# Query masking moves from the Scalar engine to GpSimd per unit; three positional-convolution taps move to the Scalar engine; Scalar slot order is rearranged

A Trainium2 kernel in raw Bass, reviewed for correctness before it was run.

## The reference

~~~python
import numpy as np
import jax
import jax.numpy as jnp
def _softmax(x, axis=-1):
    return jax.nn.softmax(x, axis=axis)
def _gelu(x):
    return jax.nn.gelu(x, approximate=True)
def _silu(x):
    return jax.nn.silu(x)
def _sigmoid(x):
    return jax.nn.sigmoid(x)
def _layernorm(x, axis=-1, eps=1e-05):
    m = jnp.mean(x, axis=axis, keepdims=True)
    v = jnp.var(x, axis=axis, keepdims=True)
    return (x - m) / jnp.sqrt(v + eps)
def _scatter_add(tgt, idx, src, axis=0):
    return tgt.at[idx].add(src)
def _segment_sum(src, seg, n):
    return jax.ops.segment_sum(src, seg, n)
kernel_name = 'mk_metaformer_d1_conv_nchw128_r2_715e45'
def setup_inputs(seed: int=0):
    np.random.seed(seed)
    _w = jnp.asarray
    def _rec_inputs():
        import jax
        import jax.numpy as jnp
        _gk = jax.random.key(seed)
        x = -9.26e-05 + 0.9999 * jax.random.normal(jax.random.fold_in(_gk, 1), (8, 64, 96, 96), jnp.float32)
        return x
    x = _rec_inputs()
    def _L0_conv_setup():
        import jax, jax.numpy as jnp
        import numpy as np
        SP = 4
        HEADS = 8
        SHIFTS = (0, 2)
        def _rel_pos_index(sp):
            coords = np.stack(np.meshgrid(np.arange(sp), np.arange(sp), indexing='ij'))
            coords = coords.reshape(2, -1)
            rel = coords[:, :, None] - coords[:, None, :]
            rel = rel.transpose(1, 2, 0).astype(np.int64)
            rel[..., 0] += sp - 1
            rel[..., 1] += sp - 1
            rel[..., 0] *= 2 * sp - 1
            return rel.sum(-1)
        def _window_attend(xh, qkv_w, lepe_w, bias, sp, heads, scale):
            B, c, H, W = xh.shape
            hd = c // heads
            h, w = (H // sp, W // sp)
            qkv = jnp.einsum('oi,bihw->bohw', qkv_w, xh)
            q, k, v = jnp.split(qkv, 3, axis=1)
            lepe = jax.lax.conv_general_dilated(v, lepe_w, (1, 1), 'SAME', feature_group_count=c)
            def part(t):
                t = t.reshape(B, hd, heads, h, sp, w, sp)
                t = t.transpose(0, 3, 5, 2, 4, 6, 1)
                return t.reshape(B * h * w, heads, sp * sp, hd)
            q, k, v, lepe = map(part, (q, k, v, lepe))
            attn = jnp.einsum('nhqc,nhkc->nhqk', q * scale, k) + bias[None]
            attn = jax.nn.softmax(attn, axis=-1)
            out = jnp.einsum('nhqk,nhkc->nhqc', attn, v) + lepe
            out = out.reshape(B, h, w, heads, sp, sp, hd)
            out = out.transpose(0, 6, 3, 1, 4, 2, 5).reshape(B, c, H, W)
            return out
        key = jax.random.key(seed)
        k1, k2, k3, k4 = jax.random.split(key, 4)
        x = jax.random.normal(k1, (8, 64, 96, 96), dtype=jnp.float32)
        qkv_w = jax.random.normal(k2, (96, 32), dtype=jnp.float32) * 0.05
        lepe_w = jax.random.normal(k3, (32, 1, 3, 3), dtype=jnp.float32) * 0.05
        bias_table = jax.random.normal(k4, (49, 8), dtype=jnp.float32) * 0.02
        return {'x': x, 'qkv_w': qkv_w, 'lepe_w': lepe_w, 'bias_table': bias_table}
    _L0_conv_all = _L0_conv_setup()
    _L0_conv_in = {k: v for k, v in _L0_conv_all.items() if k in ('qkv_w', 'lepe_w', 'bias_table')}
    del _L0_conv_all
    def _L0_ffn_setup():
        import jax, jax.numpy as jnp
        import numpy as np
        B, N, D, C, E, K = (8, 4096, 64, 64, 8, 2)
        key = jax.random.key(seed)
        k0, k1, k2 = jax.random.split(key, 3)
        x = jax.random.normal(k0, (B, N, D), dtype=jnp.float32)
        router_w = jax.random.normal(k1, (D, E), dtype=jnp.float32) * 0.05
        router_b = jnp.zeros((E,), dtype=jnp.float32)
        expert_w = jax.random.normal(k2, (E, D, C), dtype=jnp.float32) * (1.0 / np.sqrt(D))
        expert_b = jnp.zeros((E, C), dtype=jnp.float32)
        return {'x': x, 'router_w': router_w, 'router_b': router_b, 'expert_w': expert_w, 'expert_b': expert_b}
    _L0_ffn_all = _L0_ffn_setup()
    _L0_ffn_in = {k: v for k, v in _L0_ffn_all.items() if k in ('router_w', 'router_b', 'expert_w', 'expert_b')}
    del _L0_ffn_all
    return {'x': x, 'L0_conv_qkv_w': _L0_conv_in['qkv_w'], 'L0_conv_lepe_w': _L0_conv_in['lepe_w'], 'L0_conv_bias_table': _L0_conv_in['bias_table'], 'L0_ffn_router_w': _L0_ffn_in['router_w'], 'L0_ffn_router_b': _L0_ffn_in['router_b'], 'L0_ffn_expert_w': _L0_ffn_in['expert_w'], 'L0_ffn_expert_b': _L0_ffn_in['expert_b']}
def reference(x, L0_conv_qkv_w, L0_conv_lepe_w, L0_conv_bias_table, L0_ffn_router_w, L0_ffn_router_b, L0_ffn_expert_w, L0_ffn_expert_b):
    import jax
    import jax.numpy as jnp
    def _L0_conv_ref(x, qkv_w, lepe_w, bias_table):
        import jax, jax.numpy as jnp
        import numpy as np
        SP = 4
        HEADS = 8
        SHIFTS = (0, 2)
        def _rel_pos_index(sp):
            coords = np.stack(np.meshgrid(np.arange(sp), np.arange(sp), indexing='ij'))
            coords = coords.reshape(2, -1)
            rel = coords[:, :, None] - coords[:, None, :]
            rel = rel.transpose(1, 2, 0).astype(np.int64)
            rel[..., 0] += sp - 1
            rel[..., 1] += sp - 1
            rel[..., 0] *= 2 * sp - 1
            return rel.sum(-1)
        def _window_attend(xh, qkv_w, lepe_w, bias, sp, heads, scale):
            B, c, H, W = xh.shape
            hd = c // heads
            h, w = (H // sp, W // sp)
            qkv = jnp.einsum('oi,bihw->bohw', qkv_w, xh)
            q, k, v = jnp.split(qkv, 3, axis=1)
            lepe = jax.lax.conv_general_dilated(v, lepe_w, (1, 1), 'SAME', feature_group_count=c)
            def part(t):
                t = t.reshape(B, hd, heads, h, sp, w, sp)
                t = t.transpose(0, 3, 5, 2, 4, 6, 1)
                return t.reshape(B * h * w, heads, sp * sp, hd)
            q, k, v, lepe = map(part, (q, k, v, lepe))
            attn = jnp.einsum('nhqc,nhkc->nhqk', q * scale, k) + bias[None]
            attn = jax.nn.softmax(attn, axis=-1)
            out = jnp.einsum('nhqk,nhkc->nhqc', attn, v) + lepe
            out = out.reshape(B, h, w, heads, sp, sp, hd)
            out = out.transpose(0, 6, 3, 1, 4, 2, 5).reshape(B, c, H, W)
            return out
        B, C, H, W = x.shape
        c = C // 2
        hd = c // HEADS
        scale = hd ** (-0.5)
        idx = _rel_pos_index(SP)
        bias = bias_table[idx.reshape(-1)].reshape(SP * SP, SP * SP, HEADS)
        bias = bias.transpose(2, 0, 1)
        results = []
        for s in SHIFTS:
            xs = jnp.roll(x, (-s, -s), axis=(1, 2)) if s > 0 else x
            halves = (xs[:, :c], xs[:, c:])
            outs = [_window_attend(xh, qkv_w, lepe_w, bias, SP, HEADS, scale) for xh in halves]
            if s > 0:
                outs = [jnp.roll(o, (s, s), axis=(1, 2)) for o in outs]
            results.append(jnp.concatenate(outs, axis=1))
        return results[0] + results[1]
    def _L0_ffn_ref(x, router_w, router_b, expert_w, expert_b):
        import jax, jax.numpy as jnp
        import numpy as np
        B, N, D, C, E, K = (8, 4096, 64, 64, 8, 2)
        router_probs = jax.nn.softmax(x @ router_w + router_b, axis=-1)
        top_p, top_i = jax.lax.top_k(router_probs, K)
        top_p = top_p / jnp.sum(top_p, axis=-1, keepdims=True)
        expert_out = jnp.einsum('bnd,edc->bnec', x, expert_w) + expert_b
        gathered = jnp.take_along_axis(expert_out, top_i[..., None], axis=2)
        return jnp.einsum('bnk,bnkc->bnc', top_p, gathered)
    def _gn(v, G=32, eps=1e-05):
        B_, C_, H_, W_ = v.shape
        g = v.reshape(B_, G, C_ // G, H_, W_)
        m = jnp.mean(g, axis=(2, 3, 4), keepdims=True)
        s = jnp.var(g, axis=(2, 3, 4), keepdims=True)
        return ((g - m) / jnp.sqrt(s + eps)).reshape(v.shape)
    def _ln_c(v, eps=1e-06):
        m = jnp.mean(v, axis=1, keepdims=True)
        s = jnp.var(v, axis=1, keepdims=True)
        return (v - m) / jnp.sqrt(s + eps)
    def _ln_t(v, eps=1e-05):
        m = jnp.mean(v, axis=-1, keepdims=True)
        s = jnp.var(v, axis=-1, keepdims=True)
        return (v - m) / jnp.sqrt(s + eps)
    def _to_tokens(v):
        B_, C_, H_, W_ = v.shape
        return v.reshape(B_, C_, H_ * W_).transpose(0, 2, 1)
    def _from_tokens(t, like):
        B_, C_, H_, W_ = like.shape
        return t.transpose(0, 2, 1).reshape(B_, C_, H_, W_)
    x = x + _L0_conv_ref(_ln_c(x), L0_conv_qkv_w, L0_conv_lepe_w, L0_conv_bias_table)
    t = _to_tokens(x)
    t = t + _L0_ffn_ref(_ln_t(t), L0_ffn_router_w, L0_ffn_router_b, L0_ffn_expert_w, L0_ffn_expert_b)
    x = _from_tokens(t, x)
    return x
_drawn_inputs = setup_inputs
def setup_inputs(seed=0):
    import zlib
    import numpy as np
    out = dict(_drawn_inputs(seed))
    spreads = {'L0_ffn_router_b': (0.0, 0.1), 'L0_ffn_expert_b': (0.0, 0.1)}
    factors = {'L0_conv_bias_table': 2.965}
    for name, (base, spread) in spreads.items():
        noise = np.random.default_rng([zlib.crc32(name.encode()), seed]).standard_normal(out[name].shape)
        drawn = base * np.exp(spread * noise) if base else spread * noise
        out[name] = jnp.asarray(drawn.astype(out[name].dtype))
    for name, factor in factors.items():
        out[name] = (out[name] * factor).astype(out[name].dtype)
    return out
~~~

## The kernel before

This version passed the check below.

Parts that the change does not touch are left out, as marked.

~~~python
from contextlib import ExitStack
import numpy as np
import concourse.bass as bass
from concourse import mybir
FP32 = mybir.dt.float32
BF16 = mybir.dt.bfloat16
ALU = mybir.AluOpType
ACT = mybir.ActivationFunctionType
AX = mybir.AxisListType
B, C, H, W = 8, 64, 96, 96
CH = C // 2
HEADS, HD = 8, 4
SP = 4
TOK = SP * SP
E = 8
ROLL = 2
STRIPS = H // SP
SPX = SP * W
WIN = W // SP
UW = 8
UNITS = WIN // UW
UPX = UW * TOK
KEYS = 4 * TOK
UK = UW * KEYS
PADW = W + 2
TSLOT = 2 * UNITS
TBLK = SPX // 128
GE = 2 * E
N_UNIT, N_STRIP, N_TILE = B * STRIPS * UNITS, B * STRIPS, B * STRIPS // 2
IMT = STRIPS // 2
LN1_EPS, LN2_EPS = 1e-6, 1e-5
POOL_TAPS_AT, DVE_TAPS_AT = (2, 2, 1), (1, 1, 2)
POOL_TAPS, DVE_TAPS = sum(POOL_TAPS_AT), sum(DVE_TAPS_AT)
LAG = dict(
    centre=0, variance=1, value=2, query_key=3,
    place_bias=5, score=6, shift=7, total=8, mask_v=8, turn_p=9, turn_v=9, product=10, pick=11,
    mask_q=4, copy_v=6, pool_taps=7, taps=10, add_taps=13,
    store_z=13, load_tile=24, tile_sum=27, tile_variance=28, router=29, logits=30, gates=31,
    gap_exp=33, turn_gates=34, experts=35, tile_out=39)
PERIOD = 2 * TSLOT
DEPTH = LAG["tile_out"]
HEAD = -(-DEPTH // PERIOD) * PERIOD
EXPERT_AT = {(0, 0): 0, (0, 1): 1, (1, 0): 2, (1, 1): 3, (2, 0): 4, (2, 1): 5, (3, 0): 6, (3, 1): 7}
class Slot:
    def __init__(self, number, turn=None):
        self.n, self.turn = number, turn
    def _item(self, lag, span, total):
        at = self.n - LAG[lag]
        if self.turn is None and not 0 <= at // span < total:
            return None
        k = at // span
        return (k if self.turn is None else self.turn * (PERIOD // span) + k), k
    def unit(self, lag):
        return self._item(lag, 1, N_UNIT)
    def strip(self, lag):
        return self._item(lag, UNITS, N_STRIP) if (self.n - LAG[lag]) % UNITS == 0 else None
    def in_strip(self, lag):
        got = self._item(lag, UNITS, N_STRIP)
        return got and (*got, (self.n - LAG[lag]) % UNITS)
    def tile(self, lag):
        return self._item(lag, TSLOT, N_TILE) if (self.n - LAG[lag]) % TSLOT == 0 else None
    def in_tile(self, lag):
        got = self._item(lag, TSLOT, N_TILE)
        return got and (*got, (self.n - LAG[lag]) % TSLOT)
    def later(self, residue, least):
        assert self.turn is None or residue >= least
        return residue >= least
# ... lines 68 to 78 left out
def _constants():
# ... lines 80 to 84 left out
    parts = {
# ... lines 86 to 95 left out
        "rank": np.tile(E - np.arange(E), (128, 1)),
# ... lines 97 to 104 left out
CONST_AT, CONSTS = _constants()
def metaformer_block(nc, x, qkv_w, lepe_w, bias_table, router_w, router_b, expert_w, expert_b, consts, out):
    ctx = ExitStack()
    with ctx:
        def sb(name, shape, dt=FP32):
            return ctx.enter_context(nc.sbuf_tensor(name, shape, dt))
        def sem(name):
            return ctx.enter_context(nc.semaphore(name))
        def sems(name):
            return [sem(name + "0"), sem(name + "1")]
        z = nc.dram_tensor("z", [2, B, C, H, W], FP32, kind="Internal").ap()
        const_sb = sb("const_sb", [128, CONSTS.shape[1]])
        def const(name, rows=128):
            at, n = CONST_AT[name]
            return const_sb[0:rows, at:at + n]
# ... lines 120 to 133 left out
        xs = sb("xs", [128, 4, SPX])
        vpad = sb("vpad", [128, (H + 2) * PADW])
        sq = sb("sq", [128, 2, SPX])
        rstd = sb("rstd", [128, 2, SPX])
        q_sb = sb("q_sb", [128, 2, SPX])
        v_sb = sb("v_sb", [128, 2, SPX])
        qx = sb("qx", [128, 2, WIN, 128])
        kx = sb("kx", [128, 2, WIN, KEYS])
        vx = sb("vx", [128, 2, UW, 128])
        vt = sb("vt", [128, 2, UW, 128])
        prob = sb("prob", [128, 4, UK])
        probT = sb("probT", [128, 2, UW, KEYS])
        row_max = sb("row_max", [128, 2, UW * 4])
        row_sum = sb("row_sum", [128, 2, UW * 4])
        row_inv = sb("row_inv", [128, 2, UW * 4])
        att = sb("att", [128, 2, SPX])
        tap_sb = sb("tap_sb", [128, 2, SPX])
        lepe_p = sb("lepe_p", [128, 2, SPX])
        lepe = sb("lepe", [128, 2, SPX])
        fin = sb("fin", [128, 2, SPX])
        xt = sb("xt", [128, 2, SPX])
        z0t = sb("z0t", [128, 2, SPX])
        z2t = sb("z2t", [128, 2, SPX])
# ... lines 157 to 168 left out
        banks = [ctx.enter_context(nc.psum_tensor(f"bank{n}", [128, 512], FP32)) for n in range(8)]
        bank_s, bank_o, bank_t, bank_p, bank_g, bank_f = banks[0:2], banks[2], banks[3], banks[4:6], banks[6], banks[7]
        bias_loaded, const_loaded, const_made, const_step = (
            sem("bias_loaded"), sem("const_loaded"), sem("const_made"), sem("const_step"))
        weights_cleared = sem("weights_cleared")
        x_loaded = sems("x_loaded")
        xc_made, xc_saved, sq_made, var_made = sem("xc_made"), sem("xc_saved"), sem("sq_made"), sem("var_made")
        ln_made, rstd_made, xn_made = sem("ln_made"), sem("rstd_made"), sem("xn_made")
        v_made, v_saved, q_made, k_made = sem("v_made"), sem("v_saved"), sem("q_made"), sem("k_made")
        q_saved, kx_made, v_copied = sem("q_saved"), sem("kx_made"), sem("v_copied")
        qx_made, vx_made = sem("qx_made"), sem("vx_made")
        bias_turned, bias_made, bias_placed = sem("bias_turned"), sem("bias_made"), sem("bias_placed")
        score_made, max_made, shifted = sem("score_made"), sem("max_made"), sem("shifted")
        exp_made, sum_made, inv_made, prob_made = sem("exp_made"), sem("sum_made"), sem("inv_made"), sem("prob_made")
        probT_made, vT_made, vt_saved = sem("probT_made"), sem("vT_made"), sem("vt_saved")
        pv_made, picked = sem("pv_made"), sem("picked")
        pool_tap, pool_lepe_made, lepe_step, fin_step, fin_made = (
            sem("pool_tap"), sem("pool_lepe_made"), sem("lepe_step"), sem("fin_step"), sem("fin_made"))
        z_stored, tile_loaded, out_stored = sems("z_stored"), sems("tile_loaded"), sems("out_stored")
        y_step, y_made = sem("y_step"), sem("y_made")
        fc_made, fc_saved, fsq_made, fvar_made = sem("fc_made"), sem("fc_saved"), sem("fsq_made"), sem("fvar_made")
        fln_made, frstd_made, yn_made = sem("fln_made"), sem("frstd_made"), sem("yn_made")
        logitT_made, logitT_saved, logit_made = sem("logitT_made"), sem("logitT_saved"), sem("logit_made")
        logit_saved, gap_made, gap_exp, gate_step = (
            sem("logit_saved"), sem("gap_made"), sem("gap_exp"), sem("gate_step"))
        gates_made, gateT_made, gateT_saved = sem("gates_made"), sem("gateT_made"), sem("gateT_saved")
        gate_spread, gx_made, expert_made, y_out_made = (
            sem("gate_spread"), sem("gx_made"), sem("expert_made"), sem("y_out_made"))
        passed = sem("passed")
        def wait_alone(eng, signal, count):
            eng.wait_ge(signal, count)
# ... lines 200 to 202 left out
        def by_window(flat):
            return flat.rearrange("p (n r w) -> p n r w", r=SP, w=SP)
        def vrows(k, dr, dw):
            return vpad[:, bass.ds((k % STRIPS) * (SP * PADW) + (dr + 1) * PADW, SP * PADW)].rearrange(
                "p (r w) -> p r w", w=PADW)[:, :, dw + 1:dw + 1 + W]
# ... lines 208 to 211 left out
        LOGITS_AT = UW * 32
        MM = nc.tensor.matmul
        N_CONST_MADE = 6
        N_WEIGHT_DMAS = 1 + 3 + 8 + 2 + 12 + 4 + 6
        X_DMAS, Z_DMAS, TILE_DMAS = 5, 7, 7
        block = ctx.enter_context(nc.Block())
        @block.sync
        def _(sp):
            sp.dma_start(const_sb[:, :], consts).then_inc(const_loaded, 16)
            with nc.allow_non_contiguous_dma("small weights, once"):
                tab = bias_table.rearrange("(a b) h -> a (b h)", a=2 * SP - 1)
                for rj in range(SP):
                    for wj in range(SP):
                        j = rj * SP + wj
                        sp.dma_start(bias_all[j:j + 1, :, :].rearrange("p (r w) h -> p r (w h)", r=SP),
                                     tab[SP - 1 - rj:2 * SP - 1 - rj, (SP - 1 - wj) * HEADS:(2 * SP - 1 - wj) * HEADS]
                                     .unsqueeze(0)).then_inc(bias_loaded, 16)
                sp.wait_ge(bias_loaded, 16 * TOK)
                for k in range(1, 4):
                    sp.dma_start(bias_all[k * TOK:(k + 1) * TOK, :, :], bias_all[0:TOK, :, :]).then_inc(const_loaded, 16)
                taps = lepe_w.rearrange("(q m y) o r w -> m q y (o r w)", m=2, y=2)
                for b in range(2):
                    for g in range(4):
                        at = b * 64 + g * 16
                        sp.dma_start(lepe_sb[at:at + 16, :], taps[b, 0:8]).then_inc(const_loaded, 16)
                for half in range(2):
                    sp.dma_start(router_bias[half * E:(half + 1) * E, :],
# ... lines 239 to 269 left out
            def slot(s):
# ... lines 271 to 277 left out
                if st := s.strip("store_z"):
                    k, r = st
                    wait_alone(sp, fin_made, k + 1)
                    here = bass.ds((k % STRIPS) * SPX, SPX)
                    def put(roll, m, q0, q1, part):
# ... lines 283 to 291 left out
                if ti := s.tile("load_tile"):
# ... lines 293 to 314 left out
                if ti := s.tile("tile_out"):
# ... lines 316 to 326 left out
        def _(pool):
            G = nc.gpsimd
            for buf in (wqkv[:, :, :].rearrange("p a b -> p (a b)"), router_sb[:, :],
                        expert_sb[:, :, :].rearrange("p a b -> p (a b)"), ebias_sb[:, :]):
                G.memset(buf, 0.0).then_inc(const_step, 1)
            pool.wait_ge(const_step, 4)
            pool.sem_inc(weights_cleared, 1)
            pool.wait_ge(const_loaded, 16 * N_WEIGHT_DMAS)
            def spread(dst, src, mask):
                shape = [128, UW, 8, TOK]
                return G.tensor_tensor(dst.rearrange("p n (k i) -> p n k i", i=TOK),
                                       src.rearrange("p (n i) -> p n i", i=TOK).unsqueeze(2).broadcast_to(shape),
                                       mask.unsqueeze(1).unsqueeze(3).broadcast_to(shape), ALU.mult)
            def slot(s):
                if u := s.unit("mask_v"):
                    n, r = u
                    k, kr, j = s.in_strip("mask_v")
                    pool.wait_ge(v_copied, k + 1)
                    if s.later(r, 2):
                        pool.wait_ge(vT_made, (n - 1) * 2)
                    spread(vx[:, r % 2, :, :], v_sb[:, kr % 2, j * UPX:(j + 1) * UPX], const("mask_v")).then_inc(vx_made, 1)
                if u := s.unit("total"):
                    n, r = u
                    pool.wait_ge(inv_made, n + 1)
                    pv = per_row(prob[:, r % 4, :])
                    G.tensor_tensor(pv, pv, over_keys(row_inv[:, r % 2, :]), ALU.mult).then_inc(prob_made, 1)
                if st := s.in_strip("pool_taps"):
                    k, kr, j = st
                    acc = lepe_p[:, kr % 2, :].rearrange("p (r w) -> p r w", w=W)
                    taps = range(sum(POOL_TAPS_AT[:j]), sum(POOL_TAPS_AT[:j + 1]))
                    for t in taps:
                        if t == 0:
                            pool.wait_ge(v_saved, k + 1)
                            if s.later(kr, 2):
                                pool.wait_ge(lepe_step, (k - 1) * DVE_TAPS)
                        elif kr or t > 2:
                            pool.wait_ge(pool_lepe_made, k * (POOL_TAPS - 1) + max(t - 2, 0))
                        product = tap_sb[:, t % 2, :].rearrange("p (r w) -> p r w", w=W) if t else acc
                        G.tensor_tensor(product, vrows(k, t // 3 - 1, t % 3 - 1),
                                        lepe_sb[:, t:t + 1].unsqueeze(2).broadcast_to([128, SP, W]),
                                        ALU.mult).then_inc(pool_tap, 1)
                    for t in taps:
                        if t == 0:
                            continue
                        pool.wait_ge(pool_tap, k * POOL_TAPS + (t + 1))
                        if t > 1:
                            pool.wait_ge(pool_lepe_made, k * (POOL_TAPS - 1) + (t - 1))
                        G.tensor_tensor(acc, acc, tap_sb[:, t % 2, :].rearrange("p (r w) -> p r w", w=W),
                                        ALU.add).then_inc(pool_lepe_made, 1)
            pipeline(pool, slot)
        @block.tensor
        def _(pe):
            pe.wait_ge(const_loaded, 16 * N_WEIGHT_DMAS)
            pe.wait_ge(const_made, N_CONST_MADE)
            nc.tensor.transpose(bank_t[:, 0:KEYS], bias_sb[:, :, :].rearrange("p g a -> p (g a)"),
                                const("ident", KEYS)[:, 0:KEYS]).then_inc(bias_turned, 1)
            for p in range(2):
                MM(bank_s[p][:, :], const("ident"), const_sb[:, 0:UK], start=True, stop=True).then_inc(bias_turned, 1)
            def turn_half(u, t):
                n, r = u
# ... lines 387 to 389 left out
                for w in range(4):
                    last = nc.tensor.transpose(bank_t[:, w * 128:(w + 1) * 128], vx[:, r % 2, 4 * t + w, :], const("ident"))
                last.then_inc(vT_made, 1)
            def slot(s):
                ex = s.in_tile("experts")
# ... lines 395 to 399 left out
                def expert(place):
                    e = ex and EXPERT_AT.get((ex[2], place))
                    if e is None:
                        return
                    k, r, _ = ex
                    pe.wait_ge(gx_made, k * E + (e + 1))
                    MM(bank_f[:, 0:SPX], expert_sb[:, e, :], gx[:, e % 2, :], start=False, stop=(e == E - 1))\
                        .then_inc(expert_made, 1)
                    if e + 1 < E:
                        spread_gate(k, r, e + 1)
                if u := s.unit("score"):
                    n, r = u
                    k, kr, j = s.in_strip("score")
                    pe.wait_ge(kx_made, k * 4 + 4)
                    pe.wait_ge(qx_made, k * 8 + 8)
                    pe.wait_ge(bias_placed, n + 1)
                    for w in range(UW):
                        last = MM(bank_s[r % 2][:, w * KEYS:(w + 1) * KEYS], qx[:, kr % 2, j * UW + w, :],
                                  kx[:, kr % 2, j * UW + w, :], start=False, stop=(w == UW - 1),
                                  skip_group_check=True)
                    last.then_inc(score_made, 1)
                if u := s.unit("turn_v"):
                    turn_half(u, 0)
                if ti := s.tile("turn_gates"):
                    k, r = ti
                    pe.wait_ge(q_saved, strips_to(s, 2 * k + 11))
                    pe.wait_ge(sq_made, strips_to(s, 2 * k + 12))
                    pe.wait_ge(gates_made, k + 1)
                    for blk in range(TBLK):
                        last = MM(bank_p[0][0:3 * GE, blk * 128:(blk + 1) * 128],
                                  gate_part[:, blk, :, :].rearrange("p a b -> p (a b)"), ident_bf[:, :],
                                  start=True, stop=True)
                    last.then_inc(gateT_made, 1)
                expert(0)
                if st := s.strip("variance"):
                    k, r = st
                    pe.wait_ge(sq_made, k + 1)
                    if ti := s.tile("tile_variance"):
                        pe.wait_ge(fsq_made, ti[0] + 1)
                    if s.later(r, 1):
                        pe.wait_ge(kx_made, k * 4)
                    MM(bank_p[1][:, 0:SPX], const("mean"), sq[:, r % 2, :], start=True, stop=True).then_inc(var_made, 1)
                if st := s.strip("value"):
                    k, r = st
                    pe.wait_ge(xn_made, k + 1)
                    if ti := s.tile("router"):
                        pe.wait_ge(fln_made, ti[0] + 1)
                    MM(bank_p[0][:, 0:SPX], wv[:, :], xs[:, r % 4, :], start=True, stop=True).then_inc(v_made, 1)
                if st := s.strip("query_key"):
                    k, r = st
                    if ti := s.tile("logits"):
                        pe.wait_ge(logitT_saved, ti[0] + 1)
                    pe.wait_ge(xn_made, k + 1)
                    pe.wait_ge(ln_made, k + 1)
                    MM(bank_p[1][:, 0:SPX], wqkv[:, 1, :], xs[:, r % 4, :], start=True, stop=True).then_inc(k_made, 1)
                if u := s.unit("turn_v"):
                    turn_half(u, 1)
                if st := s.strip("query_key"):
                    k, r = st
                    pe.wait_ge(xn_made, k + 1)
                    pe.wait_ge(v_saved, k + 1)
                    MM(bank_p[0][:, 0:SPX], wqkv[:, 0, :], xs[:, r % 4, :], start=True, stop=True).then_inc(q_made, 1)
                expert(1)
                if ti := s.tile("logits"):
                    k, r = ti
                    u = s.unit("product")
                    pe.wait_ge(picked, u[0] * 2 if u else N_UNIT * 2)
                    wait_alone(pe, logitT_saved, k + 1)
                    for blk in range(TBLK):
                        last = nc.tensor.transpose(bank_o[:, LOGITS_AT + blk * GE:LOGITS_AT + (blk + 1) * GE],
                                                   logitT[:, blk * 128:(blk + 1) * 128], const("ident", GE)[:, 0:GE])
                    last.then_inc(logit_made, 1)
                if u := s.unit("product"):
                    n, r = u
# ... lines 474 to 477 left out
                    if ti := s.tile("gates"):
                        pe.wait_ge(logit_saved, ti[0] + 1)
                    for w in range(UW):
                        for b in range(2):
                            last = MM(bank_o[64 * b:64 * b + 64, w * 32:(w + 1) * 32], vt[:, r % 2, w, 64 * b:64 * b + 64],
                                      probT[:, r % 2, w, b * 32:(b + 1) * 32], start=True, stop=True)
                    last.then_inc(pv_made, 1)
                if st := s.strip("centre"):
                    k, r = st
                    pe.wait_ge(x_loaded[r // 2 % 2], (k // 4 + 1) * (X_DMAS * 16))
                    if s.later(r, 1):
                        pe.wait_ge(q_saved, k)
                    MM(bank_p[0][:, 0:SPX], const("centre"), xs[:, r % 4, :], start=True, stop=True).then_inc(xc_made, 1)
                if ti := s.tile("tile_sum"):
                    k, r = ti
                    pe.wait_ge(y_made, k + 1)
                    pe.wait_ge(kx_made, strips_to(s, 2 * k + 9) * 4)
                    MM(bank_p[1][:, 0:SPX], const("centre"), y[:, r % 2, :], start=True, stop=True).then_inc(fc_made, 1)
                if ti := s.tile("tile_variance"):
                    k, r = ti
                    pe.wait_ge(fsq_made, k + 1)
                    pe.wait_ge(q_saved, strips_to(s, 2 * k + 9))
                    pe.wait_ge(sq_made, strips_to(s, 2 * k + 10))
                    if ti := s.tile("turn_gates"):
                        pe.wait_ge(gateT_saved, ti[0] + 1)
                    MM(bank_p[0][:, 0:SPX], const("mean"), ysq[:, :], start=True, stop=True).then_inc(fvar_made, 1)
                if ti := s.tile("router"):
                    k, r = ti
# ... lines 506 to 509 left out
                if ti := s.tile("turn_gates"):
# ... lines 511 to 519 left out
        def _(act):
            S = nc.scalar
            S.preload_act_table_set("natural_log_exp_and_others")
            act.wait_ge(const_loaded, 16 * N_WEIGHT_DMAS)
            S.activation(expert_sel[:, :, :].rearrange("p e n -> p (e n)"), const("expert_sel", 3 * GE),
                         ACT.Copy).then_inc(const_made, 1)
            S.activation(ident_bf[:, :], const("ident"), ACT.Copy).then_inc(const_made, 1)
            act.wait_ge(const_made, N_CONST_MADE)
            act.wait_ge(bias_turned, 3)
            S.activation(bias_tile[:, :, :], bank_t[:, 0:KEYS].unsqueeze(1).broadcast_to([128, UW, KEYS]),
                         ACT.Copy).then_inc(bias_made, 1)
            act.wait_ge(bias_made, 1)
            def save_vt(u, t):
                n, r = u
                act.wait_ge(vT_made, n * 2 + (t + 1))
                S.activation(vt[:, r % 2, 4 * t:4 * t + 4, :].rearrange("p n k -> p (n k)"), bank_t[:, :],
                             ACT.Copy).then_inc(vt_saved, 1)
            def slot(s):
                if ti := s.tile("gap_exp"):
                    act.wait_ge(gap_made, ti[0] + 1)
                    S.activation(gate_vec[:, 2, :], gate_vec[:, 2, :], ACT.Exp).then_inc(gap_exp, 1)
                if u := s.unit("shift"):
                    n, r = u
                    act.wait_ge(shifted, n + 1)
                    S.activation(prob[:, r % 4, :], prob[:, r % 4, :], ACT.Exp).then_inc(exp_made, 1)
                if u := s.unit("place_bias"):
                    n, r = u
                    if s.later(r, 2):
                        act.wait_ge(shifted, n - 1)
                    S.activation(bank_s[r % 2][:, :], bias_tile[:, :, :].rearrange("p n k -> p (n k)"),
                                 ACT.Copy).then_inc(bias_placed, 1)
                if u := s.unit("turn_v"):
                    save_vt(u, 0)
                if ti := s.tile("turn_gates"):
                    k, r = ti
                    act.wait_ge(gateT_made, k + 1)
                    S.activation(gateT[:, r % 2, :], bank_p[0][0:3 * GE, 0:SPX], ACT.Copy).then_inc(gateT_saved, 1)
                if st := s.strip("variance"):
                    k, r = st
                    act.wait_ge(var_made, k + 1)
                    S.activation(rstd[:, r % 2, :], bank_p[1][:, 0:SPX], ACT.Ln, bias=const("eps1")).then_inc(ln_made, 1)
                    act.wait_ge(ln_made, k + 1)
                    S.activation(rstd[:, r % 2, :], rstd[:, r % 2, :], ACT.Exp, scale=-0.5).then_inc(rstd_made, 1)
                if st := s.strip("value"):
                    k, r = st
                    act.wait_ge(v_made, k + 1)
                    S.activation(vrows(k, 0, 0), bank_p[0][:, 0:SPX].rearrange("p (r w) -> p r w", w=W),
                                 ACT.Copy).then_inc(v_saved, 1)
                if u := s.unit("turn_v"):
                    save_vt(u, 1)
                if st := s.strip("query_key"):
                    k, r = st
                    act.wait_ge(q_made, k + 1)
                    S.activation(by_window(q_sb[:, r % 2, :]), windows(bank_p[0][:, 0:SPX]), ACT.Copy,
                                 scale=float(HD) ** -0.5).then_inc(q_saved, 1)
                if st := s.strip("query_key"):
                    k, r = st
                    act.wait_ge(k_made, k + 1)
                    for m in range(4):
                        S.activation(kx[:, r % 2, :, m * TOK:(m + 1) * TOK].rearrange("p n (r w) -> p n r w", w=SP),
                                     windows(bank_p[1][:, 0:SPX]), ACT.Copy,
                                     scale=const("mask_k")[:, m:m + 1]).then_inc(kx_made, 1)
                if st := s.strip("centre"):
                    k, r = st
                    act.wait_ge(xc_made, k + 1)
                    S.activation(xs[:, r % 4, :], bank_p[0][:, 0:SPX], ACT.Copy).then_inc(xc_saved, 1)
                    S.activation(sq[:, r % 2, :], bank_p[0][:, 0:SPX], ACT.Square).then_inc(sq_made, 1)
                if st := s.strip("copy_v"):
                    k, r = st
                    S.activation(by_window(v_sb[:, r % 2, :]),
                                 vrows(k, 0, 0).rearrange("p r (n w) -> p n r w", w=SP), ACT.Copy).then_inc(v_copied, 1)
                if ti := s.tile("tile_sum"):
                    k, r = ti
                    act.wait_ge(fc_made, k + 1)
                    S.activation(yn[:, r % 2, :], bank_p[1][:, 0:SPX], ACT.Copy).then_inc(fc_saved, 1)
                    S.activation(ysq[:, :], bank_p[1][:, 0:SPX], ACT.Square).then_inc(fsq_made, 1)
                if ti := s.tile("tile_variance"):
                    k, r = ti
                    act.wait_ge(fvar_made, k + 1)
                    S.activation(yrstd[:, :], bank_p[0][:, 0:SPX], ACT.Ln, bias=const("eps2")).then_inc(fln_made, 1)
                    act.wait_ge(fln_made, k + 1)
                    S.activation(yrstd[:, :], yrstd[:, :], ACT.Exp, scale=-0.5).then_inc(frstd_made, 1)
                if ti := s.tile("router"):
                    k, r = ti
                    act.wait_ge(logitT_made, k + 1)
                    S.activation(logitT[:, :], bank_p[1][0:GE, 0:SPX], ACT.Identity,
                                 bias=router_bias[:, :]).then_inc(logitT_saved, 1)
                if st := s.in_strip("mask_q"):
                    k, r, j = st
                    if j < 2:
                        act.wait_ge(q_saved, k + 1)
                        for m in range(4 * j, 4 * j + 4):
                            S.activation(qx[:, r % 2, :, m * TOK:(m + 1) * TOK],
                                         q_sb[:, r % 2, :].rearrange("p (n i) -> p n i", i=TOK), ACT.Copy,
                                         scale=const("mask_q")[:, m:m + 1]).then_inc(qx_made, 1)
            pipeline(act, slot)
        @block.vector
        def _(dve):
            V = nc.vector
            V.memset(vpad[:, :], 0.0).then_inc(const_made, 1)
            dve.wait_ge(const_loaded, 16 * N_WEIGHT_DMAS)
# ... lines 621 to 625 left out
            for b in range(2):
                last = V.tensor_copy(wv[:, 64 * b:64 * b + 64].rearrange("p (q y) -> p q y", y=2),
                                     wqkv[:, 2, :].rearrange("p (q m y) -> p q m y", m=2, y=2)[:, :, b, :])
            last.then_inc(const_made, 1)
            by_head = bias_all[:, :, :].rearrange("p i (A m) -> p (i A) m", A=2)
            chained(V.tensor_tensor(by_head, by_head, const("mask_b", KEYS).unsqueeze(1).broadcast_to([KEYS, 2 * TOK, 4]),
# ... lines 632 to 644 left out
            GT = TBLK * 2
# ... lines 646 to 656 left out
            GATE_SPLIT, GATE_STEPS = 12, 22
            def gate_step_of(k, at):
# ... lines 659 to 662 left out
                else:
                    dve.wait_ge(gate_step, k * (GATE_STEPS - 2) + (at if at < GATE_SPLIT else at - 1))
                best, src, hot = (best1, logits[:, :], one1) if at < 6 else (best2, rest2, one2)
                choice = at if at < 5 else at - 6
# ... lines 667 to 698 left out
                else:
                    done = V.tensor_copy(part(2), by_block(left2))
                done.then_inc(gap_made if at == 11 else gates_made if at == 21 else gate_step, 1)
            def slot(s):
                ti = s.tile("gates")
# ... lines 704 to 709 left out
                def gate_product(place):
# ... lines 711 to 715 left out
                    if r * E + e >= 2:
                        dve.wait_ge(expert_made, k * E + e - 1)
                    V.tensor_tensor(gx[:, e % 2, :], bank_g[:, 0:SPX], yn[:, r % 2, :], ALU.mult).then_inc(gx_made, 1)
                def tap(k, r, j):
                    acc = lepe[:, r % 2, :].rearrange("p (r w) -> p r w", w=W)
                    first = lepe_p[:, r % 2, :].rearrange("p (r w) -> p r w", w=W)
                    if j == 0:
                        dve.wait_ge(v_saved, strips_to(s, k + 2))
                        dve.wait_ge(pool_lepe_made, (k + 1) * (POOL_TAPS - 1))
                    else:
                        dve.wait_ge(lepe_step, k * DVE_TAPS + j)
                    t = POOL_TAPS + j
                    V.scalar_tensor_tensor(acc, vrows(k, t // 3 - 1, t % 3 - 1), lepe_sb[:, t:t + 1],
                                           first if j == 0 else acc, ALU.mult, ALU.add).then_inc(lepe_step, 1)
                shift = s.unit("shift")
                if shift:
                    n, r = shift
                    dve.wait_ge(score_made, n + 1)
                    V.tensor_reduce(row_max[:, r % 2, :], per_row(bank_s[r % 2][:, :]), AX.X, ALU.max).then_inc(max_made, 1)
                gate_product(0)
                gate_work((0, 0), (6, 7), (0, 0))
                if yt := s.tile("tile_out"):
# ... lines 738 to 742 left out
                if shift:
                    n, r = shift
                    dve.wait_ge(max_made, n + 1)
                    V.tensor_tensor(per_row(prob[:, r % 4, :]), per_row(bank_s[r % 2][:, :]),
                                    over_keys(row_max[:, r % 2, :]), ALU.subtract).then_inc(shifted, 1)
                gate_work((0, 0), (7, 8), (12, 13))
                pick = s.unit("pick")
                if pick:
# ... lines 751 to 754 left out
                    acc = att[:, kr % 2, j * UPX:(j + 1) * UPX].rearrange("p (n i) -> p n i", i=TOK)
                    V.tensor_scalar(acc, pv[:, 0], const("mask_o")[:, 0:1], None, ALU.mult).then_inc(picked, 1)
                gate_work((0, 0), (0, 0), (13, 14))
                total_of = s.unit("total")
                if total_of:
                    n, r = total_of
                    dve.wait_ge(exp_made, n + 1)
                    V.tensor_reduce(row_sum[:, r % 2, :], per_row(prob[:, r % 4, :]), AX.X, ALU.add).then_inc(sum_made, 1)
                if pick:
                    dve.wait_ge(picked, pick[0] * 2 + 1)
                    V.scalar_tensor_tensor(acc, pv[:, 1], const("mask_o")[:, 1:2], acc, ALU.mult, ALU.add).then_inc(picked, 1)
                if yt := s.tile("tile_sum"):
                    k, r = yt
# ... lines 768 to 771 left out
                if yt := s.tile("router"):
                    k, r = yt
                    dve.wait_ge(frstd_made, k + 1)
                    V.tensor_tensor(yn[:, r % 2, :], yn[:, r % 2, :], yrstd[:, :], ALU.mult).then_inc(yn_made, 1)
                if ti:
                    k, r = ti
# ... lines 778 to 784 left out
                if yt := s.tile("tile_sum"):
                    k, r = yt
                    dve.wait_ge(y_step, k + 1)
                    V.tensor_tensor(y[:, r % 2, :], y[:, r % 2, :], z2t[:, r % 2, :], ALU.add).then_inc(y_made, 1)
                if st := s.strip("add_taps"):
                    k, r = st
                    if s.later(r, 2):
                        dve.wait_ge(z_stored[r % 2], k // 2 * (Z_DMAS * 16))
                    dve.wait_ge(lepe_step, (k + 1) * DVE_TAPS)
                    dve.wait_ge(picked, (k + 1) * (2 * UNITS))
                    V.tensor_tensor(windows(fin[:, r % 2, :]), by_window(att[:, r % 2, :]),
                                    windows(lepe[:, r % 2, :]), ALU.add).then_inc(fin_made, 1)
                gate_work((1, 2), (9, 10), (15, 16))
                gate_work((2, 3), (10, 11), (16, 17))
                gate_product(1)
                taps = s.in_strip("taps")
                if taps:
                    tap(taps[0], taps[1], sum(DVE_TAPS_AT[:taps[2]]))
                gate_work((3, 4), (11, 12), (17, 18))
                if u := s.unit("turn_p"):
                    n, r = u
                    dve.wait_ge(prob_made, n + 1)
                    V.transpose(probT[:, r % 2, :, :].rearrange("p n k -> p (n k)"), prob[:, r % 4, :]).then_inc(probT_made, 1)
                gate_work((4, 5), (0, 0), (18, 20))
                if taps and DVE_TAPS_AT[taps[2]] == 2:
                    tap(taps[0], taps[1], sum(DVE_TAPS_AT[:taps[2]]) + 1)
                if st := s.strip("variance"):
                    k, r = st
                    dve.wait_ge(rstd_made, k + 1)
                    V.tensor_tensor(xs[:, r % 4, :], xs[:, r % 4, :], rstd[:, r % 2, :], ALU.mult).then_inc(xn_made, 1)
                gate_work((5, 6), (0, 0), (20, 22))
            pipeline(dve, slot)
_INS = ["x", "L0_conv_qkv_w", "L0_conv_lepe_w", "L0_conv_bias_table", "L0_ffn_router_w", "L0_ffn_router_b",
        "L0_ffn_expert_w", "L0_ffn_expert_b"]
def kernel(**inputs):
# ... lines 820 to 828 left out
    for name, a in arrays.items():
        args.append(nc.dram_tensor(name, a.shape, _mybir.dt.from_np(a.dtype), kind="ExternalInput").ap())
    args.append(nc.dram_tensor("out_y", (B, C, H, W), _mybir.dt.float32, kind="ExternalOutput").ap())
# ... lines 832 to 835 left out
~~~

## The change

The change rebalances the engines of the pipelined block. GpSimd now spreads and masks the queries one unit at a time into a small two-slot `qx`. The Scalar engine forms the three upper-row products of the depthwise convolution, GpSimd only adds them, and the Vector engine does the remaining six taps. The exponential and the bias placement move later in the Scalar engine's slot, so that the value and normalisation steps leave earlier.

~~~diff
--- before.py
+++ after.py
@@ -28,14 +28,13 @@
 GE = 2 * E
 N_UNIT, N_STRIP, N_TILE = B * STRIPS * UNITS, B * STRIPS, B * STRIPS // 2
 IMT = STRIPS // 2
 LN1_EPS, LN2_EPS = 1e-6, 1e-5
-POOL_TAPS_AT, DVE_TAPS_AT = (2, 2, 1), (1, 1, 2)
-POOL_TAPS, DVE_TAPS = sum(POOL_TAPS_AT), sum(DVE_TAPS_AT)
+POOL_TAPS = 3
 LAG = dict(
     centre=0, variance=1, value=2, query_key=3,
-    place_bias=5, score=6, shift=7, total=8, mask_v=8, turn_p=9, turn_v=9, product=10, pick=11,
-    mask_q=4, copy_v=6, pool_taps=7, taps=10, add_taps=13,
+    mask_q=5, place_bias=5, score=6, shift=7, total=8, mask_v=8, turn_p=9, turn_v=9, product=10, pick=11,
+    copy_v=6, tap_products=6, pool_taps=7, taps=10, add_taps=13,
     store_z=13, load_tile=24, tile_sum=27, tile_variance=28, router=29, logits=30, gates=31,
     gap_exp=33, turn_gates=34, experts=35, tile_out=39)
 PERIOD = 2 * TSLOT
 DEPTH = LAG["tile_out"]
@@ -136,9 +135,9 @@
         sq = sb("sq", [128, 2, SPX])
         rstd = sb("rstd", [128, 2, SPX])
         q_sb = sb("q_sb", [128, 2, SPX])
         v_sb = sb("v_sb", [128, 2, SPX])
-        qx = sb("qx", [128, 2, WIN, 128])
+        qx = sb("qx", [128, 2, UW, 128])
         kx = sb("kx", [128, 2, WIN, KEYS])
         vx = sb("vx", [128, 2, UW, 128])
         vt = sb("vt", [128, 2, UW, 128])
         prob = sb("prob", [128, 4, UK])
@@ -146,9 +145,9 @@
         row_max = sb("row_max", [128, 2, UW * 4])
         row_sum = sb("row_sum", [128, 2, UW * 4])
         row_inv = sb("row_inv", [128, 2, UW * 4])
         att = sb("att", [128, 2, SPX])
-        tap_sb = sb("tap_sb", [128, 2, SPX])
+        tap_sb = sb("tap_sb", [128, POOL_TAPS - 1, SPX])
         lepe_p = sb("lepe_p", [128, 2, SPX])
         lepe = sb("lepe", [128, 2, SPX])
         fin = sb("fin", [128, 2, SPX])
         xt = sb("xt", [128, 2, SPX])
@@ -181,10 +180,10 @@
         score_made, max_made, shifted = sem("score_made"), sem("max_made"), sem("shifted")
         exp_made, sum_made, inv_made, prob_made = sem("exp_made"), sem("sum_made"), sem("inv_made"), sem("prob_made")
         probT_made, vT_made, vt_saved = sem("probT_made"), sem("vT_made"), sem("vt_saved")
         pv_made, picked = sem("pv_made"), sem("picked")
-        pool_tap, pool_lepe_made, lepe_step, fin_step, fin_made = (
-            sem("pool_tap"), sem("pool_lepe_made"), sem("lepe_step"), sem("fin_step"), sem("fin_made"))
+        tap_made, pool_lepe_made, lepe_step, fin_step, fin_made = (
+            sem("tap_made"), sem("pool_lepe_made"), sem("lepe_step"), sem("fin_step"), sem("fin_made"))
         z_stored, tile_loaded, out_stored = sems("z_stored"), sems("tile_loaded"), sems("out_stored")
         y_step, y_made = sem("y_step"), sem("y_made")
         fc_made, fc_saved, fsq_made, fvar_made = sem("fc_made"), sem("fc_saved"), sem("fsq_made"), sem("fvar_made")
         fln_made, frstd_made, yn_made = sem("fln_made"), sem("frstd_made"), sem("yn_made")
@@ -337,8 +336,15 @@
                 return G.tensor_tensor(dst.rearrange("p n (k i) -> p n k i", i=TOK),
                                        src.rearrange("p (n i) -> p n i", i=TOK).unsqueeze(2).broadcast_to(shape),
                                        mask.unsqueeze(1).unsqueeze(3).broadcast_to(shape), ALU.mult)
             def slot(s):
+                if u := s.unit("mask_q"):
+                    n, r = u
+                    k, kr, j = s.in_strip("mask_q")
+                    pool.wait_ge(q_saved, k + 1)
+                    if s.later(r, 2):
+                        pool.wait_ge(score_made, n - 1)
+                    spread(qx[:, r % 2, :, :], q_sb[:, kr % 2, j * UPX:(j + 1) * UPX], const("mask_q")).then_inc(qx_made, 1)
                 if u := s.unit("mask_v"):
                     n, r = u
                     k, kr, j = s.in_strip("mask_v")
                     pool.wait_ge(v_copied, k + 1)
@@ -351,28 +357,13 @@
                     pv = per_row(prob[:, r % 4, :])
                     G.tensor_tensor(pv, pv, over_keys(row_inv[:, r % 2, :]), ALU.mult).then_inc(prob_made, 1)
                 if st := s.in_strip("pool_taps"):
                     k, kr, j = st
-                    acc = lepe_p[:, kr % 2, :].rearrange("p (r w) -> p r w", w=W)
-                    taps = range(sum(POOL_TAPS_AT[:j]), sum(POOL_TAPS_AT[:j + 1]))
-                    for t in taps:
-                        if t == 0:
-                            pool.wait_ge(v_saved, k + 1)
-                            if s.later(kr, 2):
-                                pool.wait_ge(lepe_step, (k - 1) * DVE_TAPS)
-                        elif kr or t > 2:
-                            pool.wait_ge(pool_lepe_made, k * (POOL_TAPS - 1) + max(t - 2, 0))
-                        product = tap_sb[:, t % 2, :].rearrange("p (r w) -> p r w", w=W) if t else acc
-                        G.tensor_tensor(product, vrows(k, t // 3 - 1, t % 3 - 1),
-                                        lepe_sb[:, t:t + 1].unsqueeze(2).broadcast_to([128, SP, W]),
-                                        ALU.mult).then_inc(pool_tap, 1)
-                    for t in taps:
-                        if t == 0:
-                            continue
-                        pool.wait_ge(pool_tap, k * POOL_TAPS + (t + 1))
-                        if t > 1:
-                            pool.wait_ge(pool_lepe_made, k * (POOL_TAPS - 1) + (t - 1))
-                        G.tensor_tensor(acc, acc, tap_sb[:, t % 2, :].rearrange("p (r w) -> p r w", w=W),
+                    if j:
+                        pool.wait_ge(tap_made, k * POOL_TAPS + (j + 1))
+                        if j > 1:
+                            pool.wait_ge(pool_lepe_made, k * (POOL_TAPS - 1) + (j - 1))
+                        G.tensor_tensor(lepe_p[:, kr % 2, :], lepe_p[:, kr % 2, :], tap_sb[:, j - 1, :],
                                         ALU.add).then_inc(pool_lepe_made, 1)
             pipeline(pool, slot)
         @block.tensor
         def _(pe):
@@ -410,12 +401,12 @@
                 if u := s.unit("score"):
                     n, r = u
                     k, kr, j = s.in_strip("score")
                     pe.wait_ge(kx_made, k * 4 + 4)
-                    pe.wait_ge(qx_made, k * 8 + 8)
+                    pe.wait_ge(qx_made, n + 1)
                     pe.wait_ge(bias_placed, n + 1)
                     for w in range(UW):
-                        last = MM(bank_s[r % 2][:, w * KEYS:(w + 1) * KEYS], qx[:, kr % 2, j * UW + w, :],
+                        last = MM(bank_s[r % 2][:, w * KEYS:(w + 1) * KEYS], qx[:, r % 2, w, :],
                                   kx[:, kr % 2, j * UW + w, :], start=False, stop=(w == UW - 1),
                                   skip_group_check=True)
                     last.then_inc(score_made, 1)
                 if u := s.unit("turn_v"):
@@ -537,8 +528,25 @@
             def slot(s):
                 if ti := s.tile("gap_exp"):
                     act.wait_ge(gap_made, ti[0] + 1)
                     S.activation(gate_vec[:, 2, :], gate_vec[:, 2, :], ACT.Exp).then_inc(gap_exp, 1)
+                if u := s.unit("turn_v"):
+                    save_vt(u, 0)
+                if ti := s.tile("turn_gates"):
+                    k, r = ti
+                    act.wait_ge(gateT_made, k + 1)
+                    S.activation(gateT[:, r % 2, :], bank_p[0][0:3 * GE, 0:SPX], ACT.Copy).then_inc(gateT_saved, 1)
+                if st := s.strip("variance"):
+                    k, r = st
+                    act.wait_ge(var_made, k + 1)
+                    S.activation(rstd[:, r % 2, :], bank_p[1][:, 0:SPX], ACT.Ln, bias=const("eps1")).then_inc(ln_made, 1)
+                    act.wait_ge(ln_made, k + 1)
+                    S.activation(rstd[:, r % 2, :], rstd[:, r % 2, :], ACT.Exp, scale=-0.5).then_inc(rstd_made, 1)
+                if st := s.strip("value"):
+                    k, r = st
+                    act.wait_ge(v_made, k + 1)
+                    S.activation(vrows(k, 0, 0), bank_p[0][:, 0:SPX].rearrange("p (r w) -> p r w", w=W),
+                                 ACT.Copy).then_inc(v_saved, 1)
                 if u := s.unit("shift"):
                     n, r = u
                     act.wait_ge(shifted, n + 1)
                     S.activation(prob[:, r % 4, :], prob[:, r % 4, :], ACT.Exp).then_inc(exp_made, 1)
@@ -548,25 +556,8 @@
                         act.wait_ge(shifted, n - 1)
                     S.activation(bank_s[r % 2][:, :], bias_tile[:, :, :].rearrange("p n k -> p (n k)"),
                                  ACT.Copy).then_inc(bias_placed, 1)
                 if u := s.unit("turn_v"):
-                    save_vt(u, 0)
-                if ti := s.tile("turn_gates"):
-                    k, r = ti
-                    act.wait_ge(gateT_made, k + 1)
-                    S.activation(gateT[:, r % 2, :], bank_p[0][0:3 * GE, 0:SPX], ACT.Copy).then_inc(gateT_saved, 1)
-                if st := s.strip("variance"):
-                    k, r = st
-                    act.wait_ge(var_made, k + 1)
-                    S.activation(rstd[:, r % 2, :], bank_p[1][:, 0:SPX], ACT.Ln, bias=const("eps1")).then_inc(ln_made, 1)
-                    act.wait_ge(ln_made, k + 1)
-                    S.activation(rstd[:, r % 2, :], rstd[:, r % 2, :], ACT.Exp, scale=-0.5).then_inc(rstd_made, 1)
-                if st := s.strip("value"):
-                    k, r = st
-                    act.wait_ge(v_made, k + 1)
-                    S.activation(vrows(k, 0, 0), bank_p[0][:, 0:SPX].rearrange("p (r w) -> p r w", w=W),
-                                 ACT.Copy).then_inc(v_saved, 1)
-                if u := s.unit("turn_v"):
                     save_vt(u, 1)
                 if st := s.strip("query_key"):
                     k, r = st
                     act.wait_ge(q_made, k + 1)
@@ -587,8 +578,17 @@
                 if st := s.strip("copy_v"):
                     k, r = st
                     S.activation(by_window(v_sb[:, r % 2, :]),
                                  vrows(k, 0, 0).rearrange("p r (n w) -> p n r w", w=SP), ACT.Copy).then_inc(v_copied, 1)
+                if st := s.in_strip("tap_products"):
+                    k, r, j = st
+                    if j == 0 and s.later(r, 2):
+                        act.wait_ge(lepe_step, (k - 2) * (9 - POOL_TAPS) + 1)
+                    elif j and r:
+                        act.wait_ge(pool_lepe_made, (k - 1) * (POOL_TAPS - 1) + j)
+                    product = tap_sb[:, j - 1, :] if j else lepe_p[:, r % 2, :]
+                    S.activation(product.rearrange("p (r w) -> p r w", w=W), vrows(k, -1, j - 1), ACT.Copy,
+                                 scale=lepe_sb[:, j:j + 1]).then_inc(tap_made, 1)
                 if ti := s.tile("tile_sum"):
                     k, r = ti
                     act.wait_ge(fc_made, k + 1)
                     S.activation(yn[:, r % 2, :], bank_p[1][:, 0:SPX], ACT.Copy).then_inc(fc_saved, 1)
@@ -603,16 +603,8 @@
                     k, r = ti
                     act.wait_ge(logitT_made, k + 1)
                     S.activation(logitT[:, :], bank_p[1][0:GE, 0:SPX], ACT.Identity,
                                  bias=router_bias[:, :]).then_inc(logitT_saved, 1)
-                if st := s.in_strip("mask_q"):
-                    k, r, j = st
-                    if j < 2:
-                        act.wait_ge(q_saved, k + 1)
-                        for m in range(4 * j, 4 * j + 4):
-                            S.activation(qx[:, r % 2, :, m * TOK:(m + 1) * TOK],
-                                         q_sb[:, r % 2, :].rearrange("p (n i) -> p n i", i=TOK), ACT.Copy,
-                                         scale=const("mask_q")[:, m:m + 1]).then_inc(qx_made, 1)
             pipeline(act, slot)
         @block.vector
         def _(dve):
             V = nc.vector
@@ -722,9 +714,9 @@
                     if j == 0:
                         dve.wait_ge(v_saved, strips_to(s, k + 2))
                         dve.wait_ge(pool_lepe_made, (k + 1) * (POOL_TAPS - 1))
                     else:
-                        dve.wait_ge(lepe_step, k * DVE_TAPS + j)
+                        dve.wait_ge(lepe_step, k * (9 - POOL_TAPS) + j)
                     t = POOL_TAPS + j
                     V.scalar_tensor_tensor(acc, vrows(k, t // 3 - 1, t % 3 - 1), lepe_sb[:, t:t + 1],
                                            first if j == 0 else acc, ALU.mult, ALU.add).then_inc(lepe_step, 1)
                 shift = s.unit("shift")
@@ -789,26 +781,26 @@
                 if st := s.strip("add_taps"):
                     k, r = st
                     if s.later(r, 2):
                         dve.wait_ge(z_stored[r % 2], k // 2 * (Z_DMAS * 16))
-                    dve.wait_ge(lepe_step, (k + 1) * DVE_TAPS)
+                    dve.wait_ge(lepe_step, (k + 1) * (9 - POOL_TAPS))
                     dve.wait_ge(picked, (k + 1) * (2 * UNITS))
                     V.tensor_tensor(windows(fin[:, r % 2, :]), by_window(att[:, r % 2, :]),
                                     windows(lepe[:, r % 2, :]), ALU.add).then_inc(fin_made, 1)
                 gate_work((1, 2), (9, 10), (15, 16))
                 gate_work((2, 3), (10, 11), (16, 17))
                 gate_product(1)
                 taps = s.in_strip("taps")
                 if taps:
-                    tap(taps[0], taps[1], sum(DVE_TAPS_AT[:taps[2]]))
+                    tap(taps[0], taps[1], 2 * taps[2])
                 gate_work((3, 4), (11, 12), (17, 18))
                 if u := s.unit("turn_p"):
                     n, r = u
                     dve.wait_ge(prob_made, n + 1)
                     V.transpose(probT[:, r % 2, :, :].rearrange("p n k -> p (n k)"), prob[:, r % 4, :]).then_inc(probT_made, 1)
                 gate_work((4, 5), (0, 0), (18, 20))
-                if taps and DVE_TAPS_AT[taps[2]] == 2:
-                    tap(taps[0], taps[1], sum(DVE_TAPS_AT[:taps[2]]) + 1)
+                if taps:
+                    tap(taps[0], taps[1], 2 * taps[2] + 1)
                 if st := s.strip("variance"):
                     k, r = st
                     dve.wait_ge(rstd_made, k + 1)
                     V.tensor_tensor(xs[:, r % 4, :], xs[:, r % 4, :], rstd[:, r % 2, :], ALU.mult).then_inc(xn_made, 1)
~~~

## The check

The check is the build for the chip, then a run in the instruction-level simulator with its race detector on. The run must end, and the outputs must be finite and agree with the reference within bounds. The ways it can end:

A. it passes
B. a data race: two accesses to the same memory (SBUF, PSUM or DRAM) that nothing orders, a PSUM bank conflict among them
C. a semaphore race: a wait that different increments can meet, or an increment or clear that is not ordered with a wait and can change what the wait sees
D. deadlock or hang: instructions wait on each other for ever, whether the build finds the cycle, the simulator stops, or the run times out
E. NaN or inf turns up in an output or on the way
F. wrong values: finite, but they differ from the reference by more than the check allows
G. a read of memory that was never written or still holds another tile's data, or an access out of bounds
H. the build refuses the kernel: no space, an operand or instruction that the hardware rules do not allow, or a check of the builder such as low-precision accumulation
I. the chip stops the program with an error

## The review, before the run

Real numbers: a unit takes one slot, a strip three, a tile six. Unit n = 3k+j belongs to strip k, and a loop turn covers 12 units or 4 strips, so the `r % 2` and `kr % 2` parities hold across turns.

**`qx`, now two unit slots.**
- GpSimd writes unit n in slot n+5, and PE reads it in slot n+6 behind `pe.wait_ge(qx_made, n + 1)`.
- Reuse waits on `score_made >= n - 1`, which means unit n-2 is scored. There is one increment per unit on both sides.
- `spread` gives the same `[w, m*16+i]` layout as the eight old activations. `mask_q` was already indexed at columns 0 to 7.

**`q_sb`, the least trusted place.** The reader moved to GpSimd, but the writer on ACT gained no wait.
- ACT rewrites buffer k%2 in slot 3k+3 after `q_made >= k+1`. The last old reader is unit 3k-4, which brings `qx_made` to 3k-3.
- PE in slot 3k+3 runs the score of unit 3k-3 first, and that waits for `qx_made >= 3k-2`. Only then does it issue the query matmul that raises `q_made`.
- The write is therefore ordered through PE. The first case with reuse, k=2, meets the score of unit 3 in slot 9. The last strip (slot 576) still has a score.

**`lepe_p`.**
- ACT writes product 0 in slot 3k+6 behind `lepe_step >= (k-2)*6+1`, which is exactly the first Vector tap of strip k-2, the only reader of `first`.
- That tap had waited for both GpSimd adds, so they are ordered too.
- The GpSimd adds wait for `tap_made >= 3k+2` and `3k+3`. The second add also waits for its predecessor.
- The Vector engine waits for `pool_lepe_made >= 2(k+1)`, and there are two adds per strip.

**`tap_sb`.** Slot j-1 is written for strip k after `pool_lepe_made >= 2(k-1)+j`, the add that read it for strip k-1. The `elif j and r` guard skips only strip 0.

**`vpad` read by ACT.**
- `vrows(k, -1, j-1)` matches taps 0 to 2 and reads strips k-1 and k.
- ACT has no direct wait on its own `v_saved`. It did wait for `q_made >= k+1` in slot 3k+3, and PE raises that only after `v_saved >= k+1`. `copy_v` already rests on this.
- The zero border is covered by `const_made`, and `lepe_sb` by `const_loaded`. Rows are overwritten only 24 strips later.

**Six Vector taps.** Calls `2*taps[2]` and `+1` give j = 0 to 5, so t = 3 to 8. `lepe_step` counts six per strip in every visible wait. The last tap runs in slot 3k+12, before `add_taps` in 3k+13.

**ACT reordering.**
- The half-0 `vt` save, gate copy, variance and value no longer follow the exponential.
- `vt` is protected by PE order through `vT_made`. `rstd` is protected because PE waited on `xn_made` for strip k-2 before raising the new `var_made`. `place_bias` keeps its `shifted` wait.

**Cycles.**
- ACT slot s now needs PE up to the value matmul before `exp`. PE there needs ACT and Vector work of slot s-1, plus `gate_product(0)` of slot s.
- That product precedes the Vector subtract and needs no `exp` of slot s. The Vector sum in slot s needs `exp_made` from ACT slot s-1.
- PE's new wait on GpSimd reaches back to slot s-1, and GpSimd's `total` there needs Vector slot s-1. The ACT product waits reach GpSimd and Vector slot s-2. No loop closes.

**PSUM.** `bank_s`, `bank_t` and `bank_p` keep their waits, and the order of the value, variance and gate copies among themselves is unchanged.

**Build and numerics.** `qx` shrinks, so SBUF space is easier. `ACT.Copy` with a per-partition scale and a register-addressed `vrows` input both existed on ACT. GpSimd operands are all SBUF. The tap sum starts with the same product and stays in fp32. Every element of `qx`, `lepe_p` and `tap_sb` is written before use.

**Residual doubt.** Omitted lines could still count on the old `qx_made` or tap totals; nothing visible suggests it.

A 0.87, B 0.05, C 0.01, D 0.03, E 0.005, F 0.015, G 0.005, H 0.01, I 0.005

Forecast: A

## The result

The version passed the check.

## Which parts matter

Each of these was run through the same check:

- the change without its part at lines 541 to 591 (from `if u := s.unit("shift"):`) of the kernel before: deadlocked ("DeadlockException: Deadlock detected! / simulate(): machine quiescent with 30 timeline(s) still parked — deadlock: /   core 0 I-1041: parked on SemWait { wait: SyncWait { sync_type: semaphore, id: 138, ant_name: Some("tap_made"), wait_mode: sem_ge_imm, wait_value: Some(2), wait_reg: None }, receive_overhead_ns: 35 }")

## Why

The change passes because each buffer that got a new writer or reader has a counted order. Some of those orders run through PE rather than through a wait beside the access.

**`q_sb`.** GpSimd now reads it, and ACT's rewrite has no direct wait on GpSimd. ACT rewrites the buffer for strip k in slot 3k+3, behind `act.wait_ge(q_made, k + 1)`.
- In that slot PE first runs the score of unit 3k-3, behind `pe.wait_ge(qx_made, n + 1)`, that is `qx_made >= 3k-2`. Only afterwards does it issue the query matmul that raises `q_made`.
- The last reader of the old contents is unit 3k-4, whose increment makes the count 3k-3, so it is covered. Even if the query matmul stood before the score in PE's slot, the score of unit 3k-4 in slot 3k+2 would already have waited for `qx_made >= 3k-3`, so that read would still be covered (not run).

**`qx`, two unit slots.** Unit n is written after `pool.wait_ge(score_made, n - 1)`, so unit n-2 has been scored. With `n - 2` there, the spread could overwrite a slot that PE still reads (not run).

**`lepe_p`.** ACT's product 0 waits with `act.wait_ge(lepe_step, (k - 2) * (9 - POOL_TAPS) + 1)`. The `+ 1` names the first Vector tap of strip k-2, the only one that takes `first`. In the visible lines that read is also ordered by a second path: Vector's second tap in slot 3k+4 waits for the first, and ACT's `exp` in slot 3k+6, which stands before the product, waits for a `shifted` that Vector raises after both (leaving out the `+ 1` was not run).

**`tap_sb`.** Product j waits with `act.wait_ge(pool_lepe_made, (k - 1) * (POOL_TAPS - 1) + j)`, which is the add that read the same slot for strip k-1.

**Counts.** Each strip has three `tap_made`, two `pool_lepe_made` and six `lepe_step` increments. The adds wait for 3k+2 and 3k+3. The Vector engine waits for 2(k+1) before its first tap and 6(k+1) before `add_taps`.

**`vpad` on ACT.** `tap_products` has no wait on `v_saved`. In slot 3k+3 ACT waited for `q_made`, which PE raises only after `pe.wait_ge(v_saved, k + 1)`. The products of strip k start in slot 3k+6.

**Order within a slot.** PE's variance and value work of a slot does not need that slot's `exp` in any visible line, so ACT may serve them before it.

**The run with a part left out.** Lines 541 to 591 span the ACT reordering and also the place where `tap_products` is inserted. On ACT that block would stand after `copy_v` and before `tile_sum`. It would raise `tap_made` to 2 in slot 7, with product j=1 of strip 0.
- On GpSimd the first wait on `tap_made` stands in slot 8, `pool.wait_ge(tap_made, k * POOL_TAPS + (j + 1))` with k=0 and j=1, so 2. That agrees with the tool's `tap_made` and `Some(2)`.
- With the block gone, no visible line increments `tap_made`, so the waiter has no producer.

That run shows that the producer is needed. It does not show that the reordering is needed, since both were left out together. The variants named above were not run, the omitted lines were not checked, and nothing shown measures whether the new balance is faster.

## On a chip

Nothing shown ran on a chip, so the pass covers only the schedules and rules that the simulator models. The page "PSUM — Partial Sum Buffer" of the Trainium skill says that the chip does not arbitrate two engines on one bank and quadrant but raises an error and can return wrong data. The waits around `bank_s`, `bank_t` and `bank_p` must therefore also hold under real timing.

## The review in hindsight

The review forecast a pass and was right. The step that decided it was following the `q_sb` rewrite, which has no direct wait on GpSimd, through PE: the score of unit 3k-3 waits for `qx_made >= 3k-2` and stands before the query matmul that raises `q_made`. It closed the `vpad` read by ACT in the same way, through `q_made` and `v_saved`.

One step is slightly loose. It says that PE's new wait reaches "back to slot s-1, and GpSimd's `total` there needs Vector slot s-1". In GpSimd's slot the `mask_q` spread stands before `total`, so PE's wait needs the spread of slot s-1 and, by program order, only `total` of slot s-2. The claim made the chain longer than it is, so the conclusion that no loop closes was not harmed.

## What to carry to other kernels

When a producer or reader moves to another engine, check the rewrite of its buffer as well as the first use. If no wait stands beside the rewrite, follow the signal it does wait for through the other engine's program order and count. A new semaphore must keep its producer and its waiter together: the run that left out the products but kept the wait on `tap_made` deadlocked. When a run leaves out several edits at once, credit its failure to one edit only where the code shows that the parked wait lost its producer with it; a parked wait can also be a victim of another one.
